# A change to a kernel

A Trainium2 kernel in Tile. Each change is traced through the code before it is run; then its result is given, and at the end why.

## The kernel

This version passes the check below. Parts that the changes do not touch are left out, as marked.

~~~python
from contextlib import ExitStack
import concourse.bass as bass
import concourse.tile as tile
from concourse import mybir
from concourse.masks import make_identity
from concourse._compat import with_exitstack
FP = mybir.dt.float32
AF = mybir.ActivationFunctionType
ALU = mybir.AluOpType
AX = mybir.AxisListType
PSUM = bass.MemoryType.PSUM
DRAM = bass.MemoryType.DRAM
P = 128
BK = 512
HEAD = 8
GRP = 4
SLOT = 32
KS = 16
I32 = mybir.dt.int32
FR = mybir.dt.float32r
MAX_LOGIT = 75
HI = -4096
def _cuts(n, w):
    return [(s, min(w, n - s)) for s in range(0, n, w)]
# ... lines 25 to 47 left out
):
    nc = tc.nc
    N, C = x.shape
    assert C == P
    HD = wq.shape[0]
    assert HD == C * HEAD
    KC = HD // P
    NG = C // GRP
    rows = _cuts(N, P)
    NT = len(rows)
    NF = N // P
    REM = N - NF * P
    cols = _cuts(N, BK)
    NC = len(cols)
    assert NC <= 6
    EPS = 1e-5
    const = ctx.enter_context(tc.tile_pool(name="const", bufs=1))
    keep = ctx.enter_context(tc.tile_pool(name="keep", bufs=1))
    dram = ctx.enter_context(tc.tile_pool(name="dram", bufs=1, space=DRAM))
    ident = const.tile([P, P], FP, name="ident")
    make_identity(nc, ident)
    ones = const.tile([P, P], FP, name="ones")
    nc.gpsimd.memset(ones, 1.0)
    eps = const.tile([P, 1], FP, name="eps")
    nc.gpsimd.memset(eps, EPS)
    x_sb = keep.tile([P, NT, C], FP, name="x_sb")
    deg = keep.tile([P, NT], FP, name="deg")
    nc.gpsimd.memset(deg, 1.0)
# ... lines 76 to 81 stand in the diff
    rowbase = keep.tile([P, NT], FP, name="rowbase")
    with tc.tile_pool(name="iotas", bufs=1) as ip:
        ri = ip.tile([P, N], I32, name="ri")
        nc.gpsimd.iota(ri, pattern=[[-1, N]], base=N, channel_multiplier=0)
        nc.vector.tensor_copy(revj, ri)
        bi = ip.tile([P, NT], I32, name="bi")
        nc.gpsimd.iota(bi, pattern=[[P, NT]], base=0, channel_multiplier=1)
        nc.vector.tensor_copy(rowbase, bi)
        nc.vector.tensor_scalar_mul(rowbase, rowbase, float(N))
    adj_flat = adj.rearrange("n m -> (n m)").rearrange("(e o) -> e o", o=1)
    def columns(pool, m, sz, t, idx, val):
        k = m.shape[1]
        f = pool.tile([P, k], FP, name="col_f")
        nc.vector.tensor_scalar(f[:sz], m[:sz], -1.0, float(N), ALU.mult, ALU.add)
        nc.vector.tensor_copy(idx[:sz], f[:sz])
        e = pool.tile([P, k], FP, name="ent_f")
        nc.vector.tensor_scalar(
            e[:sz], f[:sz], rowbase[:sz, t : t + 1], float(N * N - 1), ALU.add, ALU.min
        )
        at = pool.tile([P, k], I32, name="ent")
        nc.vector.tensor_copy(at[:sz], e[:sz])
        for i in range(k):
            nc.gpsimd.indirect_dma_start(
                out=val[:sz, i : i + 1],
                out_offset=None,
                in_=adj_flat,
                in_offset=bass.IndirectOffsetOnAxis(ap=at[:sz, i : i + 1], axis=0),
            )
        there = pool.tile([P, k], FP, name="there")
# ... lines 111 to 117 stand in the diff
        m = pool.tile([P, KS], FP, name="key_m")
        for i in range(0, KS, 8):
            if i:
                nc.vector.scalar_tensor_tensor(
                    key[:sz], key[:sz], m[:sz, i - 1 : i], key[:sz], ALU.is_lt, ALU.mult
                )
            nc.vector.max(m[:sz, i : i + 8], key[:sz])
        nc.vector.tensor_copy(last[:sz, t : t + 1], m[:sz, KS - 1 : KS])
        columns(pool, m, sz, t, nbr[:, t], nval[:, t])
    def load_rows(eng, dst, src):
        if NF:
            eng.dma_start(dst[:, :NF], src[: NF * P].rearrange("(t p) c -> p t c", p=P))
        if REM:
            eng.dma_start(dst[:REM, NF], src[NF * P :])
    def store_rows(eng, dst, src):
        if NF:
            eng.dma_start(dst[: NF * P].rearrange("(t p) c -> p t c", p=P), src[:, :NF])
        if REM:
            eng.dma_start(dst[NF * P :], src[:REM, NF])
    load_rows(nc.sync, x_sb, x)
    def row_of(pool, src, name):
        r = pool.tile([1, src.shape[0]], FP, name=name)
        nc.sync.dma_start(r, src.rearrange("(o c) -> o c", o=1))
        return r
    def column_of(pool, src, name):
        r = pool.tile([src.shape[0], 1], FP, name=name)
        nc.sync.dma_start(r, src.rearrange("(c o) -> c o", o=1))
        return r
    def transposed(pool, work, ps, src, name):
        r, c = src.shape
        nr, ncc = r // P, c // P
        nat = work.tile([P, nr, c], FP, name=f"{name}_nat", tag="w_nat")
        nc.sync.dma_start(nat, src.rearrange("(t p) c -> p t c", p=P))
        dst = pool.tile([P, ncc, r], FP, name=name)
# ... lines 152 to 160 left out
    def norm_relu(pool, ps, name):
# ... lines 162 to 165 left out
        for t, (_, sz) in enumerate(rows):
# ... lines 167 to 172 left out
        for t, (_, sz) in enumerate(rows):
# ... lines 174 to 178 left out
        for t0, tw in _cuts(NT, 4):
            pt = ps.tile([P, BK], FP, name="ln_ps", tag="tr")
            s0 = rows[t0][0]
# ... lines 182 to 189 left out
    with ExitStack() as ph:
        lp = ph.enter_context(tc.tile_pool(name="l0", bufs=1))
        ap = ph.enter_context(tc.tile_pool(name="l0_adj", bufs=3))
        tp = ph.enter_context(tc.tile_pool(name="l0_adjT", bufs=3))
        ps = ph.enter_context(tc.tile_pool(name="l0_ps", bufs=4, space=PSUM))
        pm = ph.enter_context(tc.tile_pool(name="l0_pm", bufs=2, space=PSUM))
# ... lines 196 to 198 left out
        for t, (r0, sz) in enumerate(rows):
# ... lines 200 to 202 left out
            at = tp.tile([P, NT, P], FP, name="a_tr")
            for m0, mw in _cuts(NT, 4):
                pt = ps.tile([P, 4, P], FP, name="a_ps", tag="tr")
                whole = sum(rows[m0 + m][1] == P for m in range(mw))
# ... lines 207 to 215 left out
                    nc.scalar.copy(at[:REM, NF, :sz], pt[:REM, whole, :sz])
            store_rows(nc.gpsimd, adjT[:, r0 : r0 + sz], at[:, :, :sz])
        h, hT = norm_relu(lp, ps, "0")
        dinv = lp.tile([P, NT], FP, name="dinv")
        nc.scalar.activation(dinv, deg, AF.Sqrt)
        nc.vector.tensor_scalar_add(dinv, dinv, 1e-8)
        nc.vector.reciprocal(dinv, dinv)
        fc = lp.tile([P, NT, C], FP, name="fc")
        for t, (r0, sz) in enumerate(rows):
            pf = pm.tile([P, C], FP, name="fc_ps", tag="mm")
            nc.tensor.matmul(pf[:sz], hT[:, r0 : r0 + sz], w0_sb, start=True, stop=False)
            nc.tensor.matmul(pf[:sz], ones[0:1, :sz], b0_sb, start=False, stop=True)
            nc.vector.tensor_scalar_mul(fc[:sz, t], pf[:sz], dinv[:sz, t : t + 1])
        for t, (r0, sz) in enumerate(rows):
            at = tp.tile([P, NT, P], FP, name="a_tr")
            load_rows(nc.sync, at[:, :, :sz], adjT[:, r0 : r0 + sz])
            po = pm.tile([P, C], FP, name="l0_o", tag="mm")
            for m, (_, mz) in enumerate(rows):
                nc.tensor.matmul(
                    po[:sz], at[:mz, m, :sz], fc[:mz, m], start=m == 0, stop=m == NT - 1
                )
            nc.vector.scalar_tensor_tensor(
                x_sb[:sz, t], po[:sz], dinv[:sz, t : t + 1], x_sb[:sz, t], ALU.mult, ALU.add
            )
    VW = HEAD + 1
    q_c = dram.tile([P, N + 1, HEAD], FP, name="q_c")
    k_c = dram.tile([P, N + 1, HEAD], FP, name="k_c")
    v_c = dram.tile([P, N + 1, VW], FP, name="v_c")
# ... lines 244 to 251 stand in the diff
            return [(0, n, sh, r)]
        return [(0, P - sh, sh, r), (P - sh, n, 0, r + 1)]
    def from_heads(eng, dst, src, d, t0, nt, n=P):
        for p0, p1, c, r in runs(d, t0, n):
            eng.dma_start(dst[p0:p1], src[c : c + p1 - p0, r : r + nt])
# ... lines 257 to 265 stand in the diff
        op = ph.enter_context(tc.tile_pool(name="l1o", bufs=2))
        ps = ph.enter_context(tc.tile_pool(name="l1p_ps", bufs=2, space=PSUM))
        pm = ph.enter_context(tc.tile_pool(name="l1p_pm", bufs=6, space=PSUM))
        def by_head(src, name, bound=None):
            nat = wk_pool.tile([P, KC, C], FP, name=f"{name}_nat", tag="w_nat")
            nc.sync.dma_start(nat, src.rearrange("(t p) c -> p t c", p=P))
            if bound is not None:
                sq = wk_pool.tile([P, KC, C], FP, name="sq")
                n2 = wk_pool.tile([P, KC], FP, name="n2")
                nc.vector.tensor_tensor(sq, nat, nat, ALU.mult)
                nc.vector.reduce_sum(n2, sq, axis=AX.X)
                nc.vector.tensor_reduce(bound, n2, axis=AX.X, op=ALU.max)
            dst = lp.tile([P, HEAD, C], FP, name=name)
            for i0, iw in _cuts(KC, 4):
                pt = ps.tile([P, BK], FP, name="w_ps", tag="tr")
                for i in range(iw):
                    nc.tensor.transpose(pt[:, i * P : (i + 1) * P], nat[:, i0 + i], ident)
                c0, cw = i0 * P // HEAD, iw * P // HEAD
                nc.vector.tensor_copy(
                    dst[:, :, c0 : c0 + cw],
                    pt[:, : iw * P].rearrange("p (c h) -> p h c", h=HEAD),
                )
            return dst
        wT = [
            by_head(w, f"wT{i}", top[:, i : i + 1] if i < 2 else None)
            for i, w in enumerate((wq, wk, wv))
        ]
        _, hT = norm_relu(lp, ps, "1")
        zero = lp.tile([P, VW], FP, name="zero")
        nc.gpsimd.memset(zero, 0.0)
        for dst in (q_c, k_c, v_c):
            nc.sync.dma_start(dst[:, N], zero[:, : dst.shape[2]])
        for c0, cw in cols:
            for i, (dst, wd) in enumerate(((q_c, HEAD), (k_c, HEAD), (v_c, VW))):
                ot = op.tile([P, BK, wd], FP, name=f"qkv{i}")
                if i == 2:
                    nc.gpsimd.memset(ot[:, :, HEAD:], 1.0)
                for e in range(HEAD):
                    pq = pm.tile([P, BK], FP, name="qkv_ps", tag="mm")
                    nc.tensor.matmul(
                        pq[:, :cw], wT[i][:, e], hT[:, c0 : c0 + cw], start=True, stop=True
                    )
                    scale = 0.5 * C**-0.5 if i == 0 else 1.0
                    if e % 2:
                        nc.scalar.mul(ot[:, :cw, e], pq[:, :cw], scale)
# ... lines 311 to 333 stand in the diff
                    f[e].bitcast(I32), raw.bitcast(I32), HI, None, ALU.bitwise_and
                )
# ... lines 336 to 527 stand in the diff
        g_l = ph.enter_context(tc.tile_pool(name="l1g_l", bufs=1, space=PSUM))
        g_t = ph.enter_context(tc.tile_pool(name="l1g_t", bufs=1, space=PSUM))
        g_o = ph.enter_context(tc.tile_pool(name="l1g_o", bufs=1, space=PSUM))
        q_f = dram.tile([N, P, HEAD], FP, name="q_f")
# ... lines 532 to 559 stand in the diff
            for r0, sz in rows:
                for src, dst in ((q_c, q_f), (k_c, k_f), (v_c, v_f)):
                    b = gw.tile([P, P, src.shape[2]], FP, name="bounce", tag="b")
                    nc.sync.dma_start(b[:, :sz], src[:, r0 : r0 + sz])
                    nc.sync.dma_start(dst[r0 : r0 + sz].rearrange("r c h -> c r h"), b[:, :sz])
        def flat(src):
            return src.rearrange("r c h -> (r c) h")
        with tc.For_i(0, heads) as d:
            nat = []
            for src in (q_f, k_f, v_f):
                a = gp.tile([P, NT, src.shape[2]], FP, name=f"g_nat{len(nat)}")
                f = flat(src)[bass.ds(d * N, N)]
                load_rows(nc.sync, a, f)
                nat.append(a)
            q, k, v = nat
            kT = gp.tile([HEAD, N], FP, name="g_kT")
            for t, (r0, sz) in enumerate(rows):
                pt = g_t.tile([P, BK], FP, name="g_tr", tag="tr")
                nc.tensor.transpose(pt[:HEAD, :sz], k[:sz, t], ident[:sz, :sz])
                nc.vector.tensor_copy(kT[:, r0 : r0 + sz], pt[:HEAD, :sz])
            o = gp.tile([P, NT, HEAD], FP, name="g_o")
            for t, (r0, sz) in enumerate(rows):
                an = gw.tile([P, N], FP, name="g_adj")
                nc.sync.dma_start(an[:sz], adj[r0 : r0 + sz])
                pt = g_t.tile([P, BK], FP, name="g_tr", tag="tr")
                nc.tensor.transpose(pt[:HEAD, :sz], q[:sz, t], ident[:sz, :sz])
                qT = gw.tile([HEAD, P], FP, name="g_qT")
                nc.vector.tensor_copy(qT[:, :sz], pt[:HEAD, :sz])
                pl = g_l.tile([P, NC, BK], FP, name="g_l")
                for c, (c0, cw) in enumerate(cols):
                    nc.tensor.matmul(
                        pl[:sz, c, :cw], qT[:, :sz], kT[:, c0 : c0 + cw], start=True, stop=True
                    )
                    nc.vector.tensor_tensor(
                        an[:sz, c0 : c0 + cw], an[:sz, c0 : c0 + cw], pl[:sz, c, :cw], ALU.add
                    )
                mx = gw.tile([P, 1], FP, name="g_mx")
                nc.vector.tensor_reduce(mx[:sz], an[:sz], axis=AX.X, op=ALU.max)
                nc.vector.tensor_scalar_mul(mx[:sz], mx[:sz], -2.0)
                nc.scalar.activation(an[:sz], an[:sz], AF.Exp, bias=mx[:sz], scale=2.0)
                po = g_o.tile([P, VW], FP, name="g_acc")
                for m, (m0, mz) in enumerate(rows):
                    pt = g_t.tile([P, BK], FP, name="g_tr", tag="tr")
                    nc.tensor.transpose(
                        pt[:mz, :sz], an[:sz, m0 : m0 + mz], ident[:sz, :sz]
                    )
                    pT = gw.tile([P, P], FP, name="g_pT")
                    nc.vector.tensor_copy(pT[:mz, :sz], pt[:mz, :sz])
                    nc.tensor.matmul(
                        po[:sz], pT[:mz, :sz], v[:mz, m], start=m == 0, stop=m == NT - 1
                    )
                rs = gw.tile([P, 1], FP, name="g_rs")
                nc.vector.reciprocal(rs[:sz], po[:sz, HEAD:])
                nc.vector.tensor_scalar_mul(o[:sz, t], po[:sz, :HEAD], rs[:sz])
            store_rows(nc.sync, flat(o_f)[bass.ds(d * N, N)], o)
        with tc.For_i(0, once):
            for r0, sz in rows:
# ... lines 617 to 645 stand in the diff
        ap = ph.enter_context(tc.tile_pool(name="l2_adj", bufs=4))
        ps = ph.enter_context(tc.tile_pool(name="l2_ps", bufs=2, space=PSUM))
        wnT = transposed(lp, wk_pool, ps, wn2, "wnT")
        wcT = transposed(lp, wk_pool, ps, wc2, "wcT")
        bias = column_of(lp, bn2, "bn2_sb")
        bc_sb = column_of(lp, bc2, "bc2_sb")
        g_sb = column_of(lp, gamma, "g_sb")
        be_sb = column_of(lp, beta, "be_sb")
        nc.vector.tensor_tensor(bias, bias, bc_sb, ALU.add)
        h, hT = norm_relu(lp, ps, "2")
        di = lp.tile([P, NT], FP, name="di")
        nc.vector.tensor_scalar(di, deg, 0.0, None, ALU.is_equal)
        nc.vector.tensor_tensor(di, di, deg, ALU.add)
        nc.vector.reciprocal(di, di)
        diB = lp.tile([P, N], FP, name="diB")
        for t, (r0, sz) in enumerate(rows):
            dg = lp.tile([P, P], FP, name="dg", tag="dg", bufs=2)
            nc.vector.tensor_scalar_mul(dg[:sz, :sz], ident[:sz, :sz], di[:sz, t : t + 1])
            pd = ps.tile([P, BK], FP, name="d_ps", tag="tr")
            nc.tensor.matmul(pd[:, :sz], ones[:sz], dg[:sz, :sz], start=True, stop=True)
            nc.scalar.copy(diB[:, r0 : r0 + sz], pd[:, :sz])
        ag = lp.tile([C, N], FP, name="ag")
        with tc.tile_pool(name="l2_pa", bufs=1, space=PSUM) as pa:
            pg = pa.tile([C, NC, BK], FP, name="pg")
            for t, (r0, sz) in enumerate(rows):
                a = ap.tile([P, N], FP, name="a2")
                nc.sync.dma_start(a[:sz], adj[r0 : r0 + sz])
# ... lines 673 to 708 left out
    with ExitStack() as ph:
        lp = ph.enter_context(tc.tile_pool(name="l3", bufs=1))
# ... lines 711 to 717 left out
        with tc.tile_pool(name="l3w", bufs=1) as wk_pool, tc.tile_pool(
            name="l3_pw", bufs=4, space=PSUM
        ) as ps, tc.tile_pool(name="l3_tab", bufs=4) as tp:
# ... lines 721 to 742 left out
        def gated(pool, t, sz, idx, val, k):
            g = pool.tile([P, k, 2 * C], FP, name="g")
            for i in range(k):
                nc.gpsimd.indirect_dma_start(
                    out=g[:sz, i],
                    out_offset=None,
                    in_=gate_d,
                    in_offset=bass.IndirectOffsetOnAxis(ap=idx[:sz, i : i + 1], axis=0),
# ... lines 751 to 763 left out
        with tc.tile_pool(name="l3_more", bufs=2) as mp, tc.tile_pool(
            name="l3_mps", bufs=1, space=PSUM
        ) as ps:
# ... lines 767 to 777 left out
            with tc.For_i(0, rounds):
                for t, (r0, sz) in enumerate(rows):
                    key = mp.tile([P, N], FP, name="key")
# ... lines 781 to 799 left out
        gp = ph.enter_context(tc.tile_pool(name="l3_g", bufs=4))
        sm = ph.enter_context(tc.tile_pool(name="l3_sm", bufs=2))
        ps = ph.enter_context(tc.tile_pool(name="l3_ps", bufs=3, space=PSUM))
        pm = ph.enter_context(tc.tile_pool(name="l3_pm", bufs=3, space=PSUM))
        for t, (r0, sz) in enumerate(rows):
            z = gated(gp, t, sz, nbr[:, t], nval[:, t], KS)
            pu = ps.tile([C, P], FP, name="sup_ps")
# ... lines 807 to 813 left out
            po = pm.tile([P, C], FP, name="l3_o")
# ... lines 815 to 847 left out
~~~

## The check

Each version is built for the chip and then run in the instruction-level simulator with its race detector on. The run must end, and the outputs must be finite and agree with the reference within bounds. A version can fail by a data race, a semaphore race, a deadlock, NaN or inf, wrong values, a read of memory that it has not written, or a refusal by the build. The simulator fills memory that was never written with NaN and refuses most reads of bytes that still belong to an earlier tile. Tile gives a tile its slot at its first write; tiles of one tag take their slots in the order in which the code first writes them, while other ready work may be reordered; a deadlock over slots is found when the kernel is built.

## Change 1, to the kernel above

~~~diff
--- before.py
+++ after.py
@@ -76,6 +76,7 @@
     adjT = dram.tile([N, N], FP, name="adjT")
     nbr = keep.tile([P, NT, KS], I32, name="nbr")
     nval = keep.tile([P, NT, KS], FP, name="nval")
+    nc.gpsimd.memset(nval, 0.0)
     last = keep.tile([P, NT], FP, name="last")
     nc.gpsimd.memset(last, 0.0)
     revj = keep.tile([P, N], FP, name="revj")
@@ -111,7 +112,7 @@
         nc.vector.tensor_scalar(there[:sz], m[:sz], 0.0, None, ALU.is_gt)
         nc.vector.tensor_tensor(val[:sz], val[:sz], there[:sz], ALU.mult)
     def neighbours(pool, big, t, sz, a):
-        key = big.tile([P, N], FP, name="key")
+        key = big.tile([P, N], FP, name="key", tag="big")
         nc.vector.scalar_tensor_tensor(
             key[:sz], a[:sz], 0.0, revj[:sz], ALU.not_equal, ALU.mult
         )
@@ -244,8 +245,10 @@
     o_c = dram.tile([P, N, HEAD], FP, name="o_c")
     KW = NF * P + P
     VT = GRP * NT * VW
-    kT_d = dram.tile([NG, P, KW], FP, name="kT_d")
-    v_d = dram.tile([NG, P, VT + GRP * SLOT], FP, name="v_d")
+    q_n = dram.tile([N, C, HEAD], FP, name="q_n")
+    kv_n = dram.tile([N + 1, C, 2 * HEAD], FP, name="kv_n")
+    more_n = dram.tile([N, C, VW], FP, name="more_n")
+    o_g = dram.tile([NG, P, GRP * NT * VW], FP, name="o_g")
     def runs(d, t0, n=P):
         sh, r = d * N % P, d * N // P + t0
         if sh + n <= P:
@@ -257,9 +260,9 @@
     def to_heads(eng, dst, src, d, t0, nt, n=P):
         for p0, p1, c, r in runs(d, t0, n):
             eng.dma_start(dst[c : c + p1 - p0, r : r + nt], src[p0:p1])
-    top = keep.tile([P, 3], FP, name="top")
-    amax = keep.tile([P, NT], FP, name="amax")
-    nc.gpsimd.memset(amax, 0.0)
+    top = keep.tile([P, 4], FP, name="top")
+    x1_d = dram.tile([N, C], FP, name="x1_d")
+    store_rows(nc.sync, x1_d, x_sb)
     with ExitStack() as ph:
         lp = ph.enter_context(tc.tile_pool(name="l1p", bufs=1))
         wk_pool = ph.enter_context(tc.tile_pool(name="l1w", bufs=2))
@@ -311,23 +314,48 @@
                     else:
                         nc.vector.tensor_scalar_mul(ot[:, :cw, e], pq[:, :cw], scale)
                 nc.sync.dma_start(dst[:, c0 : c0 + cw], ot[:, :cw])
+    def load_wo(lp, wk_pool, ps, tag):
+        wo_nat = wk_pool.tile([P, HD], FP, name="wo_nat", tag=tag)
+        nc.sync.dma_start(wo_nat, wo)
+        wo_h = wo_nat.rearrange("p (c k) -> p k c", k=HEAD)
+        woT = lp.tile([P, HEAD, C], FP, name="woT")
+        for k0, kw in _cuts(HEAD, 4):
+            pt = ps.tile([P, 4, C], FP, name="wo_ps", tag="tr")
+            for k in range(kw):
+                nc.tensor.transpose(pt[:, k], wo_h[:, k0 + k], ident)
+            nc.vector.tensor_copy(woT[:, k0 : k0 + kw], pt[:, :kw])
+        return woT
+    def project_out(op, ps, woT, t):
+        r0, sz = rows[t]
+        o = op.tile([P, P, HEAD], FP, name="o_cr", tag="tmp")
+        nc.sync.dma_start(o[:, :sz], o_c[:, r0 : r0 + sz])
+        yield
+        po = ps.tile([P, C], FP, name="l1_o", tag="tr")
+        for k in range(HEAD):
+            nc.tensor.matmul(
+                po[:sz], o[:, :sz, k], woT[:, k], start=k == 0, stop=k == HEAD - 1
+            )
+        nc.vector.tensor_tensor(x_sb[:sz, t], x_sb[:sz, t], po[:sz], ALU.add)
+        yield
+    NB = -(-N // BK)
+    BW = -(-N // NB // 2) * 2
+    blocks = _cuts(N, BW)
+    CH = 3
     with ExitStack() as ph:
-        nat = ph.enter_context(tc.tile_pool(name="l1_nat", bufs=1))
-        atp = ph.enter_context(tc.tile_pool(name="l1_atp", bufs=NF + 2))
-        arp = ph.enter_context(tc.tile_pool(name="l1_arp", bufs=2))
+        lp = ph.enter_context(tc.tile_pool(name="l1_c", bufs=1))
+        knp = ph.enter_context(tc.tile_pool(name="l1_kn", bufs=1))
         kp = ph.enter_context(tc.tile_pool(name="l1_k", bufs=2))
-        knp = ph.enter_context(tc.tile_pool(name="l1_kn", bufs=1))
-        vp = ph.enter_context(tc.tile_pool(name="l1_v", bufs=2))
-        qp = ph.enter_context(tc.tile_pool(name="l1_q", bufs=2))
-        lg = ph.enter_context(tc.tile_pool(name="l1_lg", bufs=5))
+        lg = ph.enter_context(tc.tile_pool(name="l1_lg", bufs=4))
+        big = ph.enter_context(tc.tile_pool(name="l1_big", bufs=3))
+        tm = ph.enter_context(tc.tile_pool(name="l1_tm", bufs=2))
         sm = ph.enter_context(tc.tile_pool(name="l1_sm", bufs=2))
-        ps_l = ph.enter_context(tc.tile_pool(name="l1_psl", bufs=3, space=PSUM))
+        ps_l = ph.enter_context(tc.tile_pool(name="l1_psl", bufs=2, space=PSUM))
         ps_o = ph.enter_context(tc.tile_pool(name="l1_pso", bufs=1, space=PSUM))
         ps_t = ph.enter_context(tc.tile_pool(name="l1_pst", bufs=1, space=PSUM))
-        LAG = 3
-        BY_POOL = (2, 5, 8, 12, 15, 18)
-        def split(raw, nt, name, his, los):
-            four = knp.tile([P, nt, GRP, 4, HEAD], FP, name=name)
+        LAG = 2
+        HT = 12
+        def split(raw, his, los):
+            four = knp.tile([P, HT, GRP, 4, HEAD], FP, name="four")[:, : raw.shape[2]]
             f = [four[:, :, :, e].rearrange("p t i k -> p i t k") for e in range(4)]
             for e in his:
                 nc.vector.tensor_scalar(
@@ -336,192 +364,279 @@
             for e in los:
                 nc.gpsimd.tensor_tensor(f[e], raw, f[his[0]], ALU.subtract)
             return four
-        def first_kv(g):
-            raw = knp.tile([P, GRP, NT, HEAD], FP, name="k_raw")
-            v = vp.tile([P, VT + GRP * SLOT], FP, name="v")
+        def prepare(g, got):
+            kraw = knp.tile([P, GRP, NT, HEAD], FP, name="k_raw")
+            qraw = knp.tile([P, GRP, NT, HEAD], FP, name="q_raw")
+            v = kp.tile([P, VT + GRP * SLOT], FP, name="v")
             rest = v[:, VT:].rearrange("p (i k) -> p i k", i=GRP)
             nc.gpsimd.memset(rest, 0.0)
             vm = v[:, :VT].rearrange("p (i t k) -> p i t k", i=GRP, k=VW)
             for i in range(GRP):
                 d = g * GRP + i
-                from_heads(nc.sync, raw[:, i], k_c, d, 0, NT)
+                from_heads(nc.sync, kraw[:, i], k_c, d, 0, NT)
+                from_heads(nc.sync, qraw[:, i], q_c, d, 0, NT)
                 from_heads(nc.sync, vm[:, i], v_c, d, 0, NT)
                 if REM:
                     o = rest[SLOT * i : SLOT * i + REM, i : i + 1, :VW]
                     from_heads(nc.sync, o, v_c, d, NF, 1, REM)
-            nc.sync.dma_start(v_d[g], v)
-            four = split(raw, NT, "k_four", (0, 1), (2, 3))
+            yield
             kT = kp.tile([P, KW], FR, name="kT")
+            qT = kp.tile([P, N], FR, name="qT")
+            got.append((kT, qT, v))
             nc.gpsimd.memset(kT[:, NF * P :].bitcast(FP), 0.0)
+            for raw, his, los, dst in ((kraw, (0, 1), (2, 3), kT), (qraw, (0, 2), (1, 3), qT)):
+                for m0, mw in _cuts(NT, 4):
+                    if m0 % HT == 0:
+                        four = split(raw[:, :, m0 : min(NT, m0 + HT)], his, los)
+                        yield
+                    pt = ps_t.tile([P, BK], FP, name="f_ps", tag="tr")
+                    for m in range(mw):
+                        mz = rows[m0 + m][1]
+                        nc.tensor.transpose(
+                            pt[:, m * P : m * P + mz],
+                            four[:mz, m0 % HT + m].rearrange("p i e k -> p (i e k)"),
+                            ident[:mz, :mz],
+                        )
+                    w = min(NF - m0, mw) * P
+                    if dst is qT:
+                        w = min(N - m0 * P, mw * P)
+                    nc.vector.tensor_copy(dst[:, m0 * P : m0 * P + w], pt[:, :w])
+                    if dst is kT and w < mw * P:
+                        for i in range(GRP):
+                            b = slice(SLOT * i, SLOT * (i + 1))
+                            o = NF * P + SLOT * i
+                            nc.vector.tensor_copy(kT[b, o : o + REM], pt[b, w : w + REM])
+                    yield
+        def sums(g, oT):
+            ro = lp.tile([P, NT, GRP, VW], FP, name="o_raw")
             for m0, mw in _cuts(NT, 4):
-                pt = ps_t.tile([P, BK], FP, name="k_ps", tag="tr")
+                pt = ps_t.tile([P, 4, GRP, SLOT], FP, name="o_ps", tag="tr")
                 for m in range(mw):
-                    mz = rows[m0 + m][1]
+                    r0, mz = rows[m0 + m]
                     nc.tensor.transpose(
-                        pt[:, m * P : m * P + mz],
-                        four[:mz, m0 + m].rearrange("p i e k -> p (i e k)"),
-                        ident[:mz, :mz],
+                        pt[:mz, m].rearrange("p i k -> p (i k)"), oT[:, r0 : r0 + mz], ident
                     )
                 w = min(NF - m0, mw)
-                nc.vector.tensor_copy(kT[:, m0 * P : (m0 + w) * P], pt[:, : w * P])
+                nc.vector.tensor_copy(ro[:, m0 : m0 + w], pt[:, :w, :, :VW])
                 if w < mw:
-                    for i in range(GRP):
-                        b = slice(SLOT * i, SLOT * (i + 1))
-                        o = NF * P + SLOT * i
-                        nc.vector.tensor_copy(kT[b, o : o + REM], pt[b, w * P : w * P + REM])
-            nc.sync.dma_start(kT_d[g], kT.bitcast(FP))
-            return kT, v
-        def next_kv(g):
-            kT = kp.tile([P, KW], FR, name="kT")
-            nc.sync.dma_start(kT.bitcast(FP), kT_d[g])
-            v = vp.tile([P, VT + GRP * SLOT], FP, name="v")
-            nc.sync.dma_start(v, v_d[g])
-            return kT, v
-        def load_group(g, b0_, sub):
-            kT, v = first_kv(g) if b0_ == 0 else next_kv(g)
-            nt = len(sub)
-            raw = qp.tile([P, GRP, nt, HEAD], FP, name="q_raw")
+                    nc.vector.tensor_copy(ro[:REM, NF], pt[:REM, w, :, :VW])
+                yield
+            flat = ro.rearrange("p t i k -> p (t i k)")
+            w = NF * GRP * VW
+            nc.sync.dma_start(o_g[g, :, :w], flat[:, :w])
+            if REM:
+                nc.sync.dma_start(o_g[g, :REM, w:], flat[:REM, w:])
+            yield
+        def by_node(g):
+            w = GRP * NT * HEAD
+            raws = big.tile([P, 2 * w + GRP * NT * VW], FP, name="n_raw", tag="big")
+            raw = [
+                raws[:, o : o + w].rearrange("p (i t k) -> p i t k", i=GRP, t=NT) for o in (0, w)
+            ]
+            vr = raws[:, 2 * w :].rearrange("p (i t k) -> p i t k", i=GRP, t=NT)
             for i in range(GRP):
-                from_heads(nc.sync, raw[:, i], q_c, g * GRP + i, b0_ // P, nt)
-            four = split(raw, nt, "q_four", (0, 2), (1, 3))
-            qT = qp.tile([P, BK], FR, name="qT")
-            pt = ps_t.tile([P, BK], FP, name="q_ps", tag="tr")
-            w = 0
-            for j, (_, sz) in enumerate(sub):
-                nc.tensor.transpose(
-                    pt[:, j * P : j * P + sz],
-                    four[:sz, j].rearrange("p i e k -> p (i e k)"),
-                    ident[:sz, :sz],
-                )
-                w += sz
-            nc.vector.tensor_copy(qT[:, :w], pt[:, :w])
-            return kT, v, qT
-        def attend(group, bw, at, at_rest):
-            kT, v, qT = group
-            acc = ps_o.tile([P, BK], FP, name="acc")
-            waiting = []
-            last_t = NF if REM else NF - 1
-            def times_values():
-                t, p = waiting.pop(0)
+                d = g * GRP + i
+                from_heads(nc.sync, raw[0][:, i], k_c, d, 0, NT)
+                from_heads(nc.sync, raw[1][:, i], q_c, d, 0, NT)
+                from_heads(nc.sync, vr[:, i], v_c, d, 0, NT)
+            yield
+            kv = lp.tile([P, NT, GRP, 2, HEAD], FP, name="n_kv")
+            qn = lp.tile([P, NT, GRP, HEAD], FP, name="n_q")
+            for dst, src in (
+                (kv[:, :, :, 0], raw[0]),
+                (kv[:, :, :, 1], vr[:, :, :, :HEAD]),
+                (qn, raw[1]),
+            ):
+                nc.gpsimd.tensor_copy(dst, src.rearrange("p i t k -> p t i k"))
+                yield
+            hs = slice(g * GRP, (g + 1) * GRP)
+            store_rows(
+                nc.sync,
+                kv_n[:N, hs].rearrange("n i k -> n (i k)"),
+                kv.rearrange("p t i e k -> p t (i e k)"),
+            )
+            store_rows(
+                nc.sync, q_n[:, hs].rearrange("n i k -> n (i k)"), qn.rearrange("p t i k -> p t (i k)")
+            )
+            yield
+        def search(t):
+            r0, sz = rows[t]
+            a = big.tile([P, N], FP, name="an", tag="big")
+            nc.sync.dma_start(a[:sz], adj[r0 : r0 + sz])
+            yield
+            neighbours(sm, big, t, sz, a)
+            yield
+        def from_neighbours(t):
+            r0, sz = rows[t]
+            q = tm.tile([P, C, HEAD], FP, name="c_q", tag="c_q", bufs=1)
+            nc.sync.dma_start(q[:sz], q_n[r0 : r0 + sz])
+            w = sm.tile([P, KS], FP, name="c_w")
+            nc.scalar.activation(w[:sz], nval[:sz, t], AF.Exp, scale=2.0)
+            nc.vector.tensor_scalar_add(w[:sz], w[:sz], -1.0)
+            acc = lp.tile([P, C, VW], FP, name="c_acc")
+            nc.gpsimd.memset(acc, 0.0)
+            S = 2
+            for s0 in range(0, KS, S):
+                kv = big.tile([P, S, C, 2, HEAD], FP, name="c_kv", tag="big")
+                for e in range(S):
+                    nc.gpsimd.indirect_dma_start(
+                        out=kv[:sz, e].rearrange("p c e k -> p (c e k)"),
+                        out_offset=None,
+                        in_=kv_n.rearrange("n c k -> n (c k)"),
+                        in_offset=bass.IndirectOffsetOnAxis(
+                            ap=nbr[:sz, t, s0 + e : s0 + e + 1], axis=0
+                        ),
+                    )
+                yield
+                c = sm.tile([P, S, C], FP, name="c_c")
+                for e in range(S):
+                    z = tm.tile([P, C, HEAD], FP, name="c_z", tag="tmp")
+                    nc.vector.tensor_tensor(z[:sz], kv[:sz, e, :, 0], q[:sz], ALU.mult)
+                    yield
+                    nc.vector.reduce_sum(c[:sz, e], z[:sz], axis=AX.X)
+                    yield
+                nc.scalar.activation(c[:sz], c[:sz], AF.Exp, scale=2.0)
+                yield
+                nc.vector.tensor_tensor(
+                    c[:sz], c[:sz], w[:sz, s0 : s0 + S, None].to_broadcast([sz, S, C]), ALU.mult
+                )
+                for e in range(S):
+                    z = tm.tile([P, C, HEAD], FP, name="c_z", tag="tmp")
+                    nc.vector.tensor_tensor(
+                        z[:sz],
+                        kv[:sz, e, :, 1],
+                        c[:sz, e, :, None].to_broadcast([sz, C, HEAD]),
+                        ALU.mult,
+                    )
+                    yield
+                    nc.vector.tensor_tensor(
+                        acc[:sz, :, :HEAD], acc[:sz, :, :HEAD], z[:sz], ALU.add
+                    )
+                    nc.vector.tensor_tensor(
+                        acc[:sz, :, HEAD], acc[:sz, :, HEAD], c[:sz, e], ALU.add
+                    )
+                    yield
+            nc.sync.dma_start(more_n[r0 : r0 + sz], acc[:sz])
+            yield
+        def normalise(g):
+            w = GRP * VW
+            ro = tm.tile([P, NT, GRP, VW], FP, name="r_raw", tag="tmp")
+            co = tm.tile([P, NT, GRP, VW], FP, name="r_more", tag="c_q", bufs=1)
+            flat = ro.rearrange("p t i k -> p (t i k)")
+            nc.sync.dma_start(flat[:, : NF * w], o_g[g, :, : NF * w])
+            if REM:
+                nc.sync.dma_start(flat[:REM, NF * w :], o_g[g, :REM, NF * w :])
+            hs = slice(g * GRP, (g + 1) * GRP)
+            load_rows(
+                nc.sync,
+                co.rearrange("p t i k -> p t (i k)"),
+                more_n[:, hs].rearrange("n i k -> n (i k)"),
+            )
+            yield
+            rs = sm.tile([P, NT, GRP], FP, name="r_rs")
+            on = lp.tile([P, GRP, NT, HEAD], FP, name="r_on")
+            for t0, nt, sz in ((0, NF, P), (NF, 1, REM)):
+                if not (nt and sz):
+                    continue
+                ts = slice(t0, t0 + nt)
+                nc.vector.tensor_tensor(ro[:sz, ts], ro[:sz, ts], co[:sz, ts], ALU.add)
+                nc.vector.reciprocal(rs[:sz, ts], ro[:sz, ts, :, HEAD])
+                nc.vector.tensor_tensor(
+                    on[:sz, :, ts].rearrange("p i t k -> p t i k"),
+                    ro[:sz, ts, :, :HEAD],
+                    rs[:sz, ts, :, None].to_broadcast([sz, nt, GRP, HEAD]),
+                    ALU.mult,
+                )
                 for i in range(GRP):
-                    o = (i * NT + t) * VW if t < NF else VT + SLOT * i
+                    to_heads(nc.sync, o_c, on[:sz, i, ts], g * GRP + i, t0, nt, sz)
+                yield
+        woT = load_wo(lp, big, ps_t, "big")
+        z = lp.tile([C, 2 * HEAD], FP, name="kv_z")
+        nc.gpsimd.memset(z, 0.0)
+        nc.sync.dma_start(kv_n[N], z)
+        beside = [(search(t), -1) for t in range(NT)]
+        beside += [(by_node(g), -1) for g in range(NG)]
+        beside += [(from_neighbours(t), -1) for t in range(NT)]
+        done = 0
+        for t, (r0, sz) in enumerate(rows):
+            need = min((((r0 + sz) * P - 1) // N) // GRP, NG - 1)
+            while done <= need:
+                beside.append((normalise(done), done))
+                done += 1
+            beside.append((project_out(tm, ps_t, woT, t), need))
+        def step(summed):
+            while beside and beside[0][1] < summed:
+                try:
+                    next(beside[0][0])
+                    return
+                except StopIteration:
+                    beside.pop(0)
+        def run(gen):
+            for _ in gen:
+                pass
+        items = [(t, i) for t in range(NF) for i in range(GRP)] + ([(NF, 0)] if REM else [])
+        chunks = [items[o : o + CH] for o, _ in _cuts(len(items), CH)]
+        last_t = items[-1][0]
+        def times_values(waiting, acc, v, bw):
+            chunk, p = waiting.pop(0)
+            for e, (t, i) in enumerate(chunk):
+                for j in [i] if t < NF else range(GRP):
+                    o = (j * NT + t) * VW if t < NF else VT + SLOT * j
                     nc.tensor.matmul(
-                        acc[SLOT * i : SLOT * (i + 1), :bw],
+                        acc[SLOT * j : SLOT * (j + 1), :bw],
                         v[:, o : o + SLOT],
-                        p[:, i if t < NF else 0, :bw],
+                        p[:, e, :bw],
                         start=t == 0,
                         stop=t == last_t,
                     )
-            for t in range(NF):
-                p = lg.tile([P, GRP, BK], FP, name="p")
-                for u in range(GRP // 2):
-                    s = ps_l.tile([P, 2, BK], FP, name="sT")
-                    for e in range(2):
-                        b = slice(SLOT * (2 * u + e), SLOT * (2 * u + e + 1))
+        got = []
+        run(prepare(0, got))
+        for g in range(NG):
+            kT, qT, v = got[-1]
+            oT_new = kp.tile([P, N], FP, name="oT", bufs=1)
+            soon = []
+            if g:
+                soon.append(sums_of_last)
+            if g + 1 < NG:
+                soon.append(prepare(g + 1, got))
+            n = 0
+            for b0_, bw in blocks:
+                acc = ps_o.tile([P, BK], FP, name="acc")
+                waiting = []
+                for chunk in chunks:
+                    s = ps_l.tile([P, CH, BK], FP, name="sT")
+                    for e, (t, i) in enumerate(chunk):
+                        b = slice(SLOT * i, SLOT * (i + 1)) if t < NF else slice(0, P)
                         nc.tensor.matmul(
                             s[:, e, :bw],
                             kT[b, t * P : (t + 1) * P],
-                            qT[b, :bw],
+                            qT[b, b0_ : b0_ + bw],
                             start=True,
                             stop=True,
                         )
-                    pu = p[:, 2 * u : 2 * u + 2, :bw]
-                    if t in BY_POOL:
-                        nc.scalar.activation(pu, s[:, :, :bw], AF.Exp, scale=2.0)
+                    p = lg.tile([P, CH, BW], FP, name="p")
+                    k = len(chunk)
+                    nc.scalar.activation(p[:, :k, :bw], s[:, :k, :bw], AF.Exp, scale=2.0)
+                    waiting.append((chunk, p))
+                    if len(waiting) > LAG:
+                        times_values(waiting, acc, v, bw)
+                    n += 1
+                    if n % 4 == 0 and soon:
+                        try:
+                            next(soon[0])
+                        except StopIteration:
+                            soon.pop(0)
                     else:
-                        nc.vector.tensor_tensor(
-                            pu,
-                            s[:, :, :bw],
-                            at[t][:, None, :bw].to_broadcast([P, 2, bw]),
-                            ALU.add,
-                        )
-                if t in BY_POOL:
-                    nc.gpsimd.tensor_tensor(
-                        p[:, :, :bw],
-                        p[:, :, :bw],
-                        at[t][:, None, :bw].to_broadcast([P, GRP, bw]),
-                        ALU.mult,
-                    )
-                else:
-                    nc.scalar.activation(p[:, :, :bw], p[:, :, :bw], AF.Exp, scale=2.0)
-                waiting.append((t, p))
-                while len(waiting) > LAG:
-                    times_values()
-            if REM:
-                s = ps_l.tile([P, 2, BK], FP, name="sT")
-                nc.tensor.matmul(
-                    s[:, 0, :bw], kT[:, NF * P :], qT[:, :bw], start=True, stop=True
-                )
-                p = lg.tile([P, GRP, BK], FP, name="p")
-                nc.vector.tensor_tensor(p[:, 0, :bw], s[:, 0, :bw], at_rest[:, :bw], ALU.add)
-                nc.scalar.activation(p[:, 0, :bw], p[:, 0, :bw], AF.Exp, scale=2.0)
-                waiting.append((NF, p))
-            while waiting:
-                times_values()
-            return acc
-        def normalise(g, sub, bw, acc):
-            oT = sm.tile([P, BK], FP, name="oT")
-            nc.vector.tensor_copy(oT[:, :bw], acc[:, :bw])
-            pt = ps_t.tile([P, BK // P, GRP, SLOT], FP, name="o_ps", tag="tr")
-            on = sm.tile([P, GRP, BK // P, HEAD], FP, name="on")
-            rs = sm.tile([P, BK // P, GRP], FP, name="rs")
-            for j, (r0, sz) in enumerate(sub):
-                nc.tensor.transpose(
-                    pt[:sz, j].rearrange("p i k -> p (i k)"),
-                    oT[:, j * P : j * P + sz],
-                    ident,
-                )
-            whole = sum(sz == P for _, sz in sub)
-            for j0, nj, sz in ((0, whole, P), (whole, len(sub) - whole, REM)):
-                if not nj:
-                    continue
-                js = slice(j0, j0 + nj)
-                nc.vector.reciprocal(rs[:sz, js], pt[:sz, js, :, HEAD])
-                nc.vector.tensor_tensor(
-                    on[:sz, :, js].rearrange("p i j k -> p j i k"),
-                    pt[:sz, js, :, :HEAD],
-                    rs[:sz, js, :, None].to_broadcast([sz, nj, GRP, HEAD]),
-                    ALU.mult,
-                )
-                for i in range(GRP):
-                    to_heads(
-                        nc.sync, o_c, on[:sz, i, js], g * GRP + i, sub[j0][0] // P, nj, sz
-                    )
-        step = 0
-        for b0_, bw in cols:
-            sub = [(r0, sz) for r0, sz in rows if b0_ <= r0 < b0_ + bw]
-            at = []
-            for t in range(NF):
-                a = atp.tile([P, BK], FP, name="at")
-                nc.sync.dma_start(a[:, :bw], adjT[t * P : (t + 1) * P, b0_ : b0_ + bw])
-                if t in BY_POOL:
-                    nc.scalar.activation(a[:, :bw], a[:, :bw], AF.Exp, scale=2.0)
-                at.append(a)
-            at_rest = None
-            if REM:
-                at_rest = arp.tile([P, BK], FP, name="at_rest")
-                nc.gpsimd.memset(at_rest, 0.0)
-                for i in range(GRP):
-                    nc.sync.dma_start(
-                        at_rest[SLOT * i : SLOT * i + REM, :bw], adjT[NF * P :, b0_ : b0_ + bw]
-                    )
-            group = load_group(0, b0_, sub)
-            for g in range(NG):
-                if g + 1 < NG:
-                    after = load_group(g + 1, b0_, sub)
-                acc = attend(group, bw, at, at_rest)
-                normalise(g, sub, bw, acc)
-                group = after
-                if step % 8 == 4 and step // 8 < NT:
-                    r0, sz = rows[step // 8]
-                    a = nat.tile([P, N], FP, name="an")
-                    nc.sync.dma_start(a[:sz], adj[r0 : r0 + sz])
-                    nc.vector.tensor_reduce(
-                        amax[:sz, r0 // P : r0 // P + 1], a[:sz], axis=AX.X, op=ALU.max,
-                        apply_absolute_value=True,
-                    )
-                    neighbours(sm, nat, r0 // P, sz, a)
-                step += 1
+                        step(g - 1)
+                while waiting:
+                    times_values(waiting, acc, v, bw)
+                nc.vector.tensor_copy(oT_new[:, b0_ : b0_ + bw], acc[:, :bw])
+            for gen in soon:
+                run(gen)
+            sums_of_last = sums(g, oT_new)
+        run(sums_of_last)
+        for gen, _ in beside:
+            run(gen)
     with ExitStack() as ph:
         gp = ph.enter_context(tc.tile_pool(name="l1g", bufs=1))
         gw = ph.enter_context(tc.tile_pool(name="l1g_w", bufs=2))
@@ -532,28 +647,36 @@
         k_f = dram.tile([N, P, HEAD], FP, name="k_f")
         v_f = dram.tile([N, P, VW], FP, name="v_f")
         o_f = dram.tile([N, P, HEAD], FP, name="o_f")
-        nc.vector.tensor_reduce(
-            top[:, 2:3], amax, axis=AX.X, op=ALU.max, apply_absolute_value=True
-        )
+        vals = nval.rearrange("p t k -> p (t k)")
+        nc.vector.tensor_reduce(top[:, 2:3], vals, axis=AX.X, op=ALU.max)
+        nc.vector.tensor_reduce(top[:, 3:4], vals, axis=AX.X, op=ALU.min)
+        nc.vector.tensor_scalar_mul(top[:, 3:4], top[:, 3:4], -1.0)
+        more_than = gp.tile([P, 1], FP, name="more_than")
+        nc.vector.tensor_reduce(more_than, last, axis=AX.X, op=ALU.max)
+        nc.vector.tensor_tensor(top[:, 3:4], top[:, 3:4], more_than, ALU.max)
         pt = g_t.tile([P, BK], FP, name="g_tr", tag="tr")
-        nc.tensor.transpose(pt[:3, :P], top, ident)
-        t3 = gp.tile([3, 1], FP, name="top3")
-        nc.vector.tensor_reduce(t3, pt[:3, :P], axis=AX.X, op=ALU.max)
+        nc.tensor.transpose(pt[:4, :P], top, ident)
+        t4 = gp.tile([4, 1], FP, name="top4")
+        nc.vector.tensor_reduce(t4, pt[:4, :P], axis=AX.X, op=ALU.max)
         pt = g_t.tile([P, BK], FP, name="g_tr", tag="tr")
-        nc.tensor.transpose(pt[:1, :3], t3, ident[:3, :3])
-        bnd = gp.tile([1, 4], FP, name="bound")
-        nc.vector.tensor_copy(bnd[:, :3], pt[:1, :3])
-        nc.vector.tensor_tensor(bnd[:, 3:], bnd[:, 0:1], bnd[:, 1:2], ALU.mult)
-        nc.scalar.activation(bnd[:, 3:], bnd[:, 3:], AF.Sqrt)
+        nc.tensor.transpose(pt[:1, :4], t4, ident[:4, :4])
+        bnd = gp.tile([1, 6], FP, name="bound")
+        nc.vector.tensor_copy(bnd[:, :4], pt[:1, :4])
+        nc.vector.tensor_tensor(bnd[:, 4:5], bnd[:, 0:1], bnd[:, 1:2], ALU.mult)
+        nc.scalar.activation(bnd[:, 4:5], bnd[:, 4:5], AF.Sqrt)
         nc.vector.tensor_scalar(
             bnd[:, 2:3], bnd[:, 2:3], -2.0, float(MAX_LOGIT), ALU.mult, ALU.add
         )
         nc.vector.scalar_tensor_tensor(
-            bnd[:, 3:], bnd[:, 3:], HEAD * C * C**-0.5, bnd[:, 2:3], ALU.mult, ALU.is_le
+            bnd[:, 4:5], bnd[:, 4:5], HEAD * C * C**-0.5, bnd[:, 2:3], ALU.mult, ALU.is_le
         )
+        nc.vector.tensor_scalar(bnd[:, 5:6], bnd[:, 3:4], 0.0, None, ALU.is_le)
+        nc.vector.tensor_tensor(bnd[:, 4:5], bnd[:, 4:5], bnd[:, 5:6], ALU.mult)
         flag = gp.tile([1, 2], I32, name="flag")
-        nc.vector.tensor_scalar(flag[:, 0:1], bnd[:, 3:], -1.0, 1.0, ALU.mult, ALU.add)
-        nc.vector.tensor_scalar(flag[:, 1:2], bnd[:, 3:], -float(C), float(C), ALU.mult, ALU.add)
+        nc.vector.tensor_scalar(flag[:, 0:1], bnd[:, 4:5], -1.0, 1.0, ALU.mult, ALU.add)
+        nc.vector.tensor_scalar(
+            flag[:, 1:2], bnd[:, 4:5], -float(C), float(C), ALU.mult, ALU.add
+        )
         once = nc.values_load(flag[:, 0:1], min_val=0, max_val=1)
         heads = nc.values_load(flag[:, 1:2], min_val=0, max_val=C)
         with tc.For_i(0, once):
@@ -617,29 +740,11 @@
                 b = gw.tile([P, P, HEAD], FP, name="bounce", tag="b")
                 nc.sync.dma_start(b[:, :sz], o_f[r0 : r0 + sz].rearrange("r c h -> c r h"))
                 nc.sync.dma_start(o_c[:, r0 : r0 + sz], b[:, :sz])
-    with ExitStack() as ph:
-        lp = ph.enter_context(tc.tile_pool(name="l1q", bufs=1))
-        op = ph.enter_context(tc.tile_pool(name="l1qo", bufs=3))
-        ps = ph.enter_context(tc.tile_pool(name="l1q_ps", bufs=2, space=PSUM))
-        pm = ph.enter_context(tc.tile_pool(name="l1q_pm", bufs=4, space=PSUM))
-        wo_nat = lp.tile([P, HD], FP, name="wo_nat")
-        nc.sync.dma_start(wo_nat, wo)
-        wo_h = wo_nat.rearrange("p (c k) -> p k c", k=HEAD)
-        woT = lp.tile([P, HEAD, C], FP, name="woT")
-        for k0, kw in _cuts(HEAD, 4):
-            pt = ps.tile([P, 4, C], FP, name="wo_ps", tag="tr")
-            for k in range(kw):
-                nc.tensor.transpose(pt[:, k], wo_h[:, k0 + k], ident)
-            nc.vector.tensor_copy(woT[:, k0 : k0 + kw], pt[:, :kw])
-        for t, (r0, sz) in enumerate(rows):
-            o = op.tile([P, P, HEAD], FP, name="o_cr")
-            nc.sync.dma_start(o[:, :sz], o_c[:, r0 : r0 + sz])
-            po = pm.tile([P, C], FP, name="l1_o", tag="mm")
-            for k in range(HEAD):
-                nc.tensor.matmul(
-                    po[:sz], o[:, :sz, k], woT[:, k], start=k == 0, stop=k == HEAD - 1
-                )
-            nc.vector.tensor_tensor(x_sb[:sz, t], x_sb[:sz, t], po[:sz], ALU.add)
+            load_rows(nc.sync, x_sb, x1_d)
+            woT = load_wo(gp, gp, g_t, "wo")
+            for t in range(NT):
+                for _ in project_out(gw, g_t, woT, t):
+                    pass
     with ExitStack() as ph:
         lp = ph.enter_context(tc.tile_pool(name="l2", bufs=1))
         wk_pool = ph.enter_context(tc.tile_pool(name="l2w", bufs=2))
~~~

### Trace

1. The hunks in order.
 - Top: adds a memset of `nval`; `key` takes tag "big".
 - DRAM: `kT_d`, `v_d` go; `q_n`, `kv_n` (N+1 rows), `more_n`, `o_g`, `x1_d` come; `top` grows to 4 columns; `amax` goes.
 - Layer 1: new pools, `load_wo`, `project_out`, `prepare`, `sums`, `by_node`, `search`, `from_neighbours`, `normalise`, a list `beside`, chunks of CH=3, and PSUM `sT` of 3 banks.
 - Bound: four columns, `bnd` of 6.
 - The old projection block goes; the fallback loop reloads `x_sb` and projects again.

2. Size. N is not printed. `NC <= 6`, SLOT=32 and old BY_POOL up to 18 suggest about 21 whole tiles. The trial value is N=2708: NF=21, REM=20, NT=22, NC=6. NB=6, so BW=452 and the last block is 448, all even and below 512.

3. PSUM: `sT` 3 banks × 2 slots = 6, `acc` 1, tag "tr" 1: 8 exactly. Fallback: `g_l` 6, `g_t` 1, `g_o` 1. `wo_ps` [P,4,128] is one bank and shares "tr". It fits.

4. SBUF in bytes per partition, rounded to 32.
 - const 1056; keep 11264+96+1408+1408+96+10848+96+32=25248.
 - l1_c 3168+5632+2816+4608+2816+4096+64=23200.
 - l1_kn 2816+2816+6144=11776.
 - l1_k 2×3680+2×11264+2×10848+10848=62432.
 - l1_lg 4×5440=21760.
 - l1_big 3×16384 (`c_kv` is the largest)=49152.
 - l1_tm 2×4096+4096=12288; l1_sm 2×1760=3520.
 - Sum 210432. The Trainium skill's page on SBUF gives about 208 KiB usable, 212992. There are about 2,400 bytes left: tight but inside, for this N.

5. Is `oT` (bufs=1) overwritten before `sums` of the last group is written out? Items 21·4+1=85, chunks 29. In the first block of group g, `n % 4 == 0` fires at 4,8,...,28: seven steps. `sums` needs six steps for its cuts m0=0..20 and the seventh stores `ro`. All transposes of the old `oT` precede `tensor_copy(oT_new...)` at the block's end. No slot cycle arises.

6. Is `prepare(g+1)` finished in time? It takes 1+8+8 steps, plus the exhausted calls; a group has 174 chunks, so 43 steps. `run(gen)` finishes any rest. `got[-1]` is read at the top of the loop, before the next append. kT, qT and v have two slots, and group g-1's reads all stand before g+1's first write. `k_raw`, `q_raw` and `four` have one slot, and each rewrite follows the last transpose in code order.

7. `prepare` by hand. m0=0,4,8 use the first `four` (12 tiles); m0=12,16,20 the second (10 tiles, indices 0,4,8,9). At m0=20: mz 128 then 20; for kT w=128, then four copies of 20 columns from `pt[b, 128:148]`; for qT w=min(148,256)=148. `kT[:, 2688:]` is zeroed first, so the unfilled part is defined. qT covers all 2708 columns. The last head d=127 has r=2686, sh=108; its second run reads rows 2687..2708, and row N is zeroed, so no read leaves `k_c` or finds unwritten bytes.

8. Chunks. Chunk 0 holds (0,0),(0,1),(0,2), chunk 1 (0,3),(1,0),(1,1), chunk 28 only (21,0). Each item has its own bank of `sT`, so different row tiles never write one bank together; the Trainium skill's PSUM page names that as the danger. The activation reads `s[:, :k, :bw]`, only written banks. `acc` quadrants open with `start=t == 0`, once per j, each in its own 32 partitions, and `start` clears only its own quadrant. The rest chunk adds to all four with `stop`. LAG=2 keeps at most three `p` tiles waiting; four slots hold them.

9. Are the rest's padded keys harmless? They give exp(0)=1, times `rest` rows zeroed by memset: nothing is added.

10. Arithmetic. Before, the weight was exp(2(s+a)). Now it is exp(2s) over all plus exp(2s)(exp(2a)-1) over listed neighbours. Equal if the list is complete. A missing entry has m=0, index N, value 0, w=0; `kv_n[N]` is written from `z`, so the product is 0. A row with 16 or more entries leaves `last` positive, and then `bnd[:, 5:6]` is 0 and the fallback runs; a negative value does the same through column 3. `nval` rows beyond `sz` are covered by the new memset before the reduce.

11. Layouts. `kv` is (t, i, e, k) and `kv_n` rows are head-major with 2·HEAD, so `hs` selects 64 contiguous floats. `c_kv` reads it as [C,2,HEAD]: the same. `n_raw` places k at 0, q at 704 and v at 1408 of 2200. `o_g` is (t,i,k) both ways; REM partitions only are written and read in the tail. `more_n[:, hs]` merges to 36 floats. All agree.

12. Order of `beside`. At g=0 `-1 < -1` is false; from g=1 searches run, then by_node, then from_neighbours. `normalise(d)` needs d < g-1, so `sums(d)` has been emitted in loop d+1. `project_out(t)` stands behind every normalise up to `need`=((r0+sz)·128-1)//N//4, the last group touching those rows; t=0: 16383//2708=6, group 1. The tail loop drains what remains, after `run(sums_of_last)`. Every DRAM read thus follows its write in code order.

13. Slots of "big", "tmp", "c_q", "tr". Only the front generator of `beside` is active; `search` holds two "big" tiles, others at most one. `prepare`, `sums` and `project_out` each write and empty their "tr" tile between yields. `c_q` and `r_more` share one slot but belong to generators that do not overlap. No circular wait is found.

14. Engines. GpSimd touches no PSUM (`n_kv`, `n_q`, `four`, memsets); `raw` is SBUF. DVE reads of `pt`, `acc` and `po` have one PSUM operand each. The [4,1] transpose uses `ident[:4,:4]`.

15. Fallback. `x1_d` is stored before `project_out` changes `x_sb`, and reloaded inside `For_i(0, once)` after `o_c` is rebuilt. `load_wo(gp, gp, g_t, "wo")` adds 8 KiB, and o_cr 8 KiB, in a phase far below the limit. Use of `amax` in left-out lines cannot be seen.

16. Weighing. No fault is found. The riskiest accesses are the single `oT` slot, closed by seven steps against six needed cuts, and the space total, closed with about 2,400 bytes to spare at the assumed N. The forecast is a pass, with doubt left for N and that margin.

Verdict before the run: it passes the check (chance of passing: 77 in 100).

### Result

The version passed the check.

## Why change 1 passed

A near version produced NaN or inf:

~~~text
NonfiniteError: o_g_1867 has 96768 nan elements, 100%
~~~

From that version to this one:

~~~diff
--- before.py
+++ after.py
@@ -628,5 +628,5 @@
                             soon.pop(0)
                     else:
-                        step(g)
+                        step(g - 1)
                 while waiting:
                     times_values(waiting, acc, v, bw)
~~~

The schedule could most easily have broken in DRAM, between two generators that the Python loop interleaves. `sums(g)` writes `o_g[g]`, but for every group except the last it is advanced only inside loop g+1, from `soon`, once in four chunks and then to its end. At NT=22 it has six cuts, and the store is issued by the seventh `next`, at n=28. `normalise(d)` reads `o_g[d]` and is advanced by `step`, which can run already at n=1.

The line that keeps it right is `step(g - 1)` with `beside[0][1] < summed`. In loop g only d at most g-2 may start, and `for gen in soon: run(gen)` has finished `sums(g-2)` by the end of loop g-1. Later `normalise` calls run after `run(sums_of_last)`.

The near version used `step(g)`. Once the backlog in `beside` is used up (about 1986 steps, 148 per later group), `normalise(g-1)` can read `o_g[g-1]` before its store is traced. Tile can order a read only behind a write already in the code, so the read meets unwritten DRAM. The message fits: 96768 = 128 · 21 · 36, exactly `o_g[g, :, : NF * w]`, 100% NaN. The rule comes from the check's NaN fill and the code order; the exact group is likely around the fifteenth, not run.

On a chip. No chip run of this version is shown, and a pass in the simulator leaves that open.

The trace in hindsight. The forecast was right. Step 12 decided it: "`normalise(d)` needs d < g-1, so `sums(d)` has been emitted in loop d+1". Recounted, 174 chunks and the final drain of `soon` bear this out. Step 16 named the `oT` slot and the space as riskiest, while the near run shows the sharp edge was the bound in step 12. Step 2's N was a guess; 96768 confirms NF=21 and GRP · VW = 36, but not REM=20. Step 4's 210432 bytes recount for the printed tiles, yet tiles in left-out lines could not be included; the pass settles only that the build found room. Step 15 left uses of `amax` in omitted lines open; the build's success settles it.

To carry over. When generators interleave DRAM writers and readers at trace time, check that the gate on each reader admits it only after the writer's generator has issued its store, not merely after the writer has been created.
